# A change to a kernel

A Trainium2 kernel in raw Bass. Each change is traced through the code before it is run; then its result is given, and at the end why.

## The inputs

From the reference program:

~~~python
kernel_name = 'mk_early_fusion_d1_tok_img768_r4_e365ab'
~~~

The reference program's inputs, by name, type and shape:

~~~text
x: float32 [64, 3, 224, 224]
txt: float32 [64, 77, 192]
L0_tok_stem_w: float32 [96, 3, 4, 4]
L0_tok_stem_b: float32 [96]
L0_tok_bn1_g: float32 [96]
L0_tok_bn1_b: float32 [96]
L0_tok_bn1_m: float32 [96]
L0_tok_bn1_v: float32 [96]
L0_tok_off_w: float32 [32, 96, 4, 4]
L0_tok_off_b: float32 [32]
L0_tok_dcn_w: float32 [192, 96, 4, 4]
L0_tok_dcn_b: float32 [192]
L0_tok_bn2_g: float32 [192]
L0_tok_bn2_b: float32 [192]
L0_tok_bn2_m: float32 [192]
L0_tok_bn2_v: float32 [192]
L0_attn_u: float32 [4, 1024, 192]
L0_attn_in_proj_w: float32 [4, 192, 768]
L0_attn_conv_w: float32 [4, 384, 4]
L0_attn_conv_b: float32 [4, 384]
L0_attn_x_proj_w: float32 [4, 384, 44]
L0_attn_dt_proj_w: float32 [4, 12, 384]
L0_attn_dt_proj_b: float32 [4, 384]
L0_attn_A_log: float32 [4, 384, 16]
L0_attn_D: float32 [4, 384]
L0_attn_out_proj_w: float32 [4, 384, 192]
L0_attn_head_w1: float32 [192, 192]
L0_attn_head_b1: float32 [192]
L0_attn_head_w2: float32 [192, 192]
L0_attn_head_b2: float32 [192]
L0_ffn_w1: float32 [768, 192]
L0_ffn_b1: float32 [768]
L0_ffn_w2: float32 [192, 768]
L0_ffn_b2: float32 [192]
~~~

## The kernel

This version passes the check below. Parts that the changes do not touch are left out, as marked.

~~~python
from contextlib import ExitStack
import concourse.bass as bass
from concourse import mybir
ALU = mybir.AluOpType
ACT = mybir.ActivationFunctionType
F32 = mybir.dt.float32
BF16 = mybir.dt.bfloat16
I32 = mybir.dt.int32
U32 = mybir.dt.uint32
EPS = 1e-5
SLOPE = 0.01
D = 192
KLO, KHI = 128, 64
DI = 384
MT = DI // 128
NS = 16
RANK = 12
LAYERS = 4
TXT = 77
GRID = 14
NPOS = GRID * GRID
T = NPOS + TXT
TT = T // 3
CO = 96
HS = 56
TAPS = 16
PIT = HS + 3
NENT = PIT * PIT
QP = NPOS // 2
FH = 768
FM = FH // 128
XDR = 96 + RANK
NY = MT * T
def bcast(ap, parts):
    return ap.unsqueeze(0).to_broadcast([parts] + list(ap.shape))
def program(nc, w, out):
    NB = w["x"].shape[0]
    tab = nc.dram_tensor("tab", [2 * NENT, 4 * CO], F32, kind="Internal").ap()
    h0 = nc.dram_tensor("h0", [NB, T, D], F32, kind="Internal").ap()
    wcd = nc.dram_tensor("wcd", [LAYERS, 128, 6 * DI], F32, kind="Internal").ap()
    pad = nc.dram_tensor("pad", [LAYERS, 128, MT * NS + MT], F32, kind="Internal").ap()
    with ExitStack() as keep:
        sb = lambda n, s, d=F32: keep.enter_context(nc.sbuf_tensor(n, s, d))
# ... lines 44 to 52 left out
def setup(nc, w, c, tab, wcd, pad):
    with ExitStack() as ctx:
        sb = lambda n, s, d=F32: ctx.enter_context(nc.sbuf_tensor(n, s, d))
        sem = lambda n: ctx.enter_context(nc.semaphore(n))
# ... lines 57 to 73 left out
        tot = ctx.enter_context(nc.psum_tensor("tot", [128, 2], F32))
# ... lines 75 to 90 left out
        NZ = 2
# ... lines 92 to 116 left out
        def _(pool):
            nc.gpsimd.memset(zero[:, :], 0.0).then_inc(zeroed, 1)
            nc.gpsimd.memset(b1[:, :], 0.0).then_inc(zeroed, 1)
            nc.gpsimd.memset(m1[:, :], 0.0).then_inc(zeroed, 1)
            nc.gpsimd.memset(c["w1q"][:, :, :], 0.0).then_inc(zeroed, 1)
            nc.gpsimd.memset(c["ones"][:, :], 1.0).then_inc(zeroed, 1)
            nc.gpsimd.memset(onesq[:, :], 1.0).then_inc(zeroed, 1)
        @block.scalar
        def _(act):
            act.wait_ge(step, 2)
            nc.scalar.activation(v1[:, :], v1[:, :], ACT.Sqrt).then_inc(act_step, 1)
            nc.scalar.activation(v2[:, :], v2[:, :], ACT.Sqrt).then_inc(act_step, 1)
            nc.scalar.activation(ab[:, :], c["w1q"][:, :, :].rearrange("p a b -> p (a b)"), ACT.Abs,
                                 accum_out=asum[:, 0:1]).then_inc(act_step, 1)
            act.wait_ge(act_step, 3)
            nc.scalar.activation(ab[:, 0:FM * D], c["w2q"][:, :, :].rearrange("p a b -> p (a b)"), ACT.Abs,
                                 accum_out=asum[:, 1:2]).then_inc(act_step, 1)
            for l in range(LAYERS):
                act.wait_ge(lay_ld, 16 * 10 * (l + 1))
                nc.scalar.activation(pa[:, 0:MT * NS], pa[:, 0:MT * NS], ACT.Exp).then_inc(pa_exp, 1)
        @block.tensor
        def _(pe):
            pe.wait_ge(act_step, 4)
            pe.wait_ge(zeroed, 6)
            nc.tensor.matmul(tot[:, :], onesq[:, :], asum[:, :], start=True, stop=True).then_inc(summed, 1)
# ... lines 142 to 144 left out
            def then(ins):
                n[0] += 1
                ins.then_inc(step, 1)
                dve.wait_ge(step, n[0])
# ... lines 149 to 191 left out
def tokens(nc, w, c, tab, h0, NB):
    with ExitStack() as ctx:
        sb = lambda n, s, d=F32: ctx.enter_context(nc.sbuf_tensor(n, s, d))
        ps = lambda n, s: ctx.enter_context(nc.psum_tensor(n, s, F32))
        sem = lambda n: ctx.enter_context(nc.semaphore(n))
        HR = HS // 2
# ... lines 198 to 201 left out
        G = [sb(f"G{i}", [QP, TAPS, 4, CO]) for i in range(2)]
# ... lines 203 to 234 left out
        PIX = [(0, 5), (5, 5), (10, 4)]
        ROWS = [(0, 8), (8, 8), (16, 8), (24, 4)]
        NCH = len(PIX) + len(ROWS)
        NCV = 2 * NCH
        def walk(eng, head, tail):
            head(0, 0)
            head(1, 1)
            tail(0, 0)
            if NB > 2:
                with eng.Fori(0, (NB - 2) // 2) as i:
                    head(2 * i + 2, 0)
                    tail(2 * i + 1, 1)
                    head(2 * i + 3, 1)
                    tail(2 * i + 2, 0)
            tail(NB - 1, 1)
# ... lines 250 to 299 left out
        def _(pe):
# ... lines 301 to 329 left out
            def tail(b, j):
                for t in range(2):
# ... lines 332 to 343 left out
                    for k in range(TAPS):
                        K = 97 if k == 0 else 96
# ... lines 346 to 351 left out
            def head(b, j):
                n = 0
                for hf in range(2):
                    fills = [(112, ng * CO) for _, ng in PIX] + [(CO, nr * HS) for _, nr in ROWS]
                    for p, cols in fills:
                        act.wait_ge(cv_full, b * NCV + n + 1)
                        nc.scalar.activation(lk[0:p, n % 2, 0:cols], pc[0:p, n % 2, 0:cols], ACT.Copy,
                                             scale=SLOPE).then_inc(cv_leak, 1)
                        n += 1
# ... lines 361 to 376 left out
        def _(dve):
            def head(b, j):
# ... lines 379 to 398 left out
                def then(ins):
                    m[0] += 1
                    ins.then_inc(dstep, 1)
                    dve.wait_ge(dstep, b * 10 + m[0])
# ... lines 403 to 422 left out
                nc.vector.tensor_tensor(wt[j][:, :, 3], r2[:, :, 0], r2[:, :, 1],
                                        ALU.mult).then_inc(idx_done, 1)
            def tail(b, j):
                for t in range(2):
                    dve.wait_ge(g_done[t], (b + 1) * (16 * TAPS))
# ... lines 428 to 433 left out
                    nc.vector.tensor_tensor(g[:, :, 0:2, :], g[:, :, 0:2, :], g[:, :, 2:4, :],
                                            ALU.add).then_inc(ip_step, 1)
                    dve.wait_ge(ip_step, (2 * b + t) * 2 + 2)
                    nc.vector.tensor_tensor(g[:, :, 0, :], g[:, :, 0, :], g[:, :, 1, :],
                                            ALU.add).then_inc(ip_done, 1)
                for t in range(2):
                    dve.wait_ge(dc_leak, 2 * b + t + 1)
# ... lines 441 to 444 left out
NR = 8
AHEAD = 4
HCR = 8
PAIRS = 7
SUMS = PAIRS + 2
FILLS = 12
ONE = 1
def mixer(nc, w, c, h0, wcd, pad, out, NB):
    with ExitStack() as ctx:
        sb = lambda n, s, d=F32: ctx.enter_context(nc.sbuf_tensor(n, s, d))
        ps = lambda n, s: ctx.enter_context(nc.psum_tensor(n, s, F32))
        sem = lambda n: ctx.enter_context(nc.semaphore(n))
        two = lambda n, s, d=F32: [sb(f"{n}{i}", s, d) for i in range(2)]
        NP = NB // 2
        UNITS = 8 * NP
# ... lines 460 to 467 left out
        hw1, hw2 = sb("hw1", [128, 2, D]), sb("hw2", [128, 2, D])
        hb1, fb1 = sb("hb1", [128, 2]), sb("fb1", [128, FM])
        fb2 = sb("fb2", [1, D])
        HI, HT = two("HI", [TT, 3, D]), two("HT", [TT, 3, D])
        OT = sb("OT", [TT, 3, D])
        X0, X1 = two("X0", [128, 276]), two("X1", [128, 277])
        XC, Z, DT, U, YF = (two(n, [128, MT, T]) for n in ("XC", "Z", "DT", "U", "YF"))
        XD = two("XD", [128, T])
        SPL = two("SPL", [96, T], BF16)
        rem, unit = sb("rem", [96, T]), sb("unit", [96, T])
        AB = sb("AB", [128, MT, T])
        tiny, pause, pool_one = sb("tiny", [1, 2]), sb("pause", [1, 4]), sb("pool_one", [1, 1])
# ... lines 480 to 487 left out
        h1 = sb("h1", [128, 2, T])
# ... lines 489 to 493 left out
        pQ = ps("pQ", [128, 2, 512])
# ... lines 495 to 498 left out
        out_st = sem("out_st")
# ... lines 500 to 504 left out
        b_full, c_full, decay, bx_done, scan_done, hc_done, pair_done, y_done = (sem(n) for n in (
            "b_full", "c_full", "decay", "bx_done", "scan_done", "hc_done", "pair_done", "y_done"))
        yf_done, gated = sem("yf_done"), sem("gated")
        q_full, q_act, q_dve = sem("q_full"), sem("q_act"), sem("q_dve")
        f1_done, ot_done, hi_used = sem("f1_done"), sem("ot_done"), sem("hi_used")
# ... lines 510 to 516 left out
        FRONT_LD = 16 * 6
        LN_STEPS = 6
        TURNS = 4
        class Change:
            def __init__(self, pair, before, bank, head, incoming, tail, again):
                self.fills, self.act, self.dve, self.norms, self.nth = before
                self.head, self.incoming, self.tail = head, incoming, tail
                self.pair, self.bank, self.again = pair, bank, again
                self.seq = ""
                self.w1 = self.add("A" * FM, tail is not None)
                self.t1 = self.add("AA", incoming)
                self.h1 = self.add("AA", head is not None)
                self.hd = self.add("DDD", head is not None)
                self.t2 = self.add("AA", head is not None)
                self.w2 = self.add("DDD", tail is not None)
                self.norm2 = self.norms + (1 if incoming else 0)
                self.after = (self.fills + len(self.seq), self.act + self.seq.count("A"), self.dve + self.seq.count("D"),
                              self.norm2 + (0 if head is None else 1), self.nth + (0 if tail is None else 1))
            def add(self, fills, here):
                n = len(self.seq)
                self.seq += fills if here else ""
                return n
            def count(self, n, kind):
                return (self.act if kind == "A" else ONE + self.dve) + self.seq[:n + 1].count(kind)
        FILLS_PAIR, ACTS_PAIR, DVES_PAIR = 2 * (2 + 2 + 3 + 2 + FM + 3), 2 * (2 + 2 + 2 + FM), 2 * (3 + 3)
        def changes(p, incoming):
            before = (FILLS_PAIR * p + TURNS, ACTS_PAIR * p + TURNS, DVES_PAIR * p, 4 * p + 2, 2 * p)
            a = Change(p, before, 0, 0, incoming, None, incoming)
            b = Change(p, a.after, len(a.seq) % 2, 1, incoming, 0, incoming)
            return a, b, Change(p, b.after, (len(a.seq) + len(b.seq)) % 2, None, False, 1, incoming)
        def steps(eng, enter, step, leave):
            enter()
            step(0, 0, 0, 0, False, True, None)
            with eng.Fori(0, LAYERS - 1) as l:
# ... lines 551 to 564 left out
            leave(b, c_)
        XP_FILL = 5
        CONV_AT = {2: (0, 4), 3: (4, 7), 4: (7, 12), 5: (12, 15), 6: (15, 18)}
        LAST_SUMS = {0: 4, 2: 3, 4: 1, 7: 0}
        def pieces(i, late):
            if i <= 7 + late:
                return [i - late] if i > late else []
            return {8: [], 9: [8, 9], 10: [10]}.get(i, [i]) if late else [i]
        SUM_AT = {3: (0,), 5: (2,), 7: (4,), 9: (6,), 12: (8,), 13: (10,), 14: (14,), 15: (12, 15)}
        W2_AT = (9, 11, 13)
        def fbase(u):
            return FILLS * u + 8
        LAST_OUT = fbase(UNITS - 1) + 2
        block = ctx.enter_context(nc.Block())
        @block.sync
        def _(sp):
            sp.wait_ge(zeroed, 7)
            for n, (dst, src) in enumerate(consts):
                sp.dma_start(dst, src).then_inc(const_ld if n < len(consts) - 1 else out_st, 16)
            def load_front(l):
                for dst, src in ((wc[:, :, :].rearrange("p a b -> p (a b)"), wcd[l]),
                                 (wz[:, 0, :], w["in_z"][l, 0:KLO]), (wz[0:KHI, 1, :], w["in_z"][l, KLO:D]),
                                 (xpw[:, :, :], w["xp"][l]), (dtw[96:96 + RANK, :], w["dtw"][l]),
                                 (cdb[:, :], w["cdb"][l])):
                    sp.dma_start(dst, src).then_inc(front_ld, 16)
            def load_h(n, s):
                sp.dma_start(HI[s][:, :, :], h0[n].rearrange("(t q) d -> q t d", q=TT)).then_inc(hi_ld[s], 16)
            def layers(p, u):
                with sp.Fori(0, LAYERS - 1) as l:
                    sp.wait_ge(fr_used, ONE + fbase(8 * p + 2 * l + 1))
                    load_front(l + 1)
                    sp.wait_ge(yf_done, ONE + 8 * p + 2 * l + 1)
                    sp.dma_start(pa[0][:, :], pad[l + 1]).then_inc(pa_ld[0], 16)
                    sp.wait_ge(yf_done, ONE + 8 * p + 2 * l + 2)
                    sp.dma_start(pa[1][:, :], pad[l + 1]).then_inc(pa_ld[1], 16)
                    sp.wait_ge(fr_used, ONE + fbase(8 * p + 2 * l + 2) + 2)
                    sp.dma_start(ow[:, :, :], w["ow"][l + 1]).then_inc(ow_ld, 16)
# ... lines 602 to 607 left out
            if NP > 1:
                with sp.Fori(0, NP - 1) as p:
                    layers(p, 8 * p)
                    for s in range(2):
                        sp.wait_ge(hi_used, 2 * p + s + 1)
                        load_h(2 * p + 2 + s, s)
                    sp.wait_ge(fr_used, ONE + fbase(8 * p + 7))
# ... lines 615 to 621 left out
            layers(NP - 1, UNITS - 8)
            sp.wait_ge(out_st, 16 * (NB + 1))
        @block.gpsimd
        def _(pool):
# ... lines 626 to 628 left out
            nc.gpsimd.memset(dA[:, :, :, :], 0.0).then_inc(zeroed, 1)
            pool.wait_ge(zeroed, 5)
            nc.gpsimd.memset(h1[KHI:KHI + 1, 1, :], 1.0).then_inc(zeroed, 1)
            pool.wait_ge(zeroed, 6)
            nc.gpsimd.memset(unit[:, :], 1.0).then_inc(zeroed, 1)
            pool.wait_ge(zeroed, 7)
            nc.gpsimd.memset(pool_one[:, :], 0.0).then_inc(u_done, ONE)
            def pair(u, j):
                pool.wait_ge(hc_done, ONE + u * NS + 2 * j + 2)
                a, b = (2 * j) % HCR, (2 * j + 1) % HCR
                nc.gpsimd.tensor_tensor(hcr[:, a, :, :], hcr[:, a, :, :], hcr[:, b, :, :], ALU.add).then_inc(pair_done, 1)
                pool.wait_ge(pair_done, u * PAIRS + j + 1)
            def split(u, s):
                hi, x = SPL[s], XD[s]
                n = [0]
                def then(ins):
                    n[0] += 1
                    ins.then_inc(split_step, 1)
                    pool.wait_ge(split_step, u * 5 + n[0])
                pool.wait_ge(fr_used, ONE + (fbase(u - 1) + 2 if not isinstance(u, int) or u else 0) + XP_FILL + 1)
                then(nc.gpsimd.tensor_tensor(hi[:, :], x[0:96, :], unit[:, :], ALU.mult))
                then(nc.gpsimd.tensor_tensor(rem[:, :], x[0:96, :], hi[:, :], ALU.subtract))
                then(nc.gpsimd.tensor_tensor(hi[32:64, :], rem[32:64, :], unit[32:64, :], ALU.mult))
                then(nc.gpsimd.tensor_tensor(hi[64:96, :], rem[64:96, :], unit[64:96, :], ALU.mult))
                then(nc.gpsimd.tensor_tensor(rem[64:96, :], rem[64:96, :], hi[64:96, :], ALU.subtract))
                nc.gpsimd.tensor_tensor(hi[64:96, :], rem[64:96, :], unit[64:96, :], ALU.mult).then_inc(split_done, 1)
                pool.wait_ge(split_done, u + 1)
            def step_size(u, s):
                pool.wait_ge(dt_log, u + 1)
                nc.gpsimd.tensor_tensor(DT[s][:, :, :], DT[s][:, :, :], AB[:, :, :], ALU.add).then_inc(dt_done, 1)
                pool.wait_ge(dt_done, u + 1)
                nc.gpsimd.tensor_tensor(U[s][:, :, :], DT[s][:, :, :], XC[s][:, :, :], ALU.mult).then_inc(u_done, 1)
                pool.wait_ge(u_done, ONE + u + 1)
            def gate(v, s):
                pool.wait_ge(yf_done, ONE + v + 1)
                pool.wait_ge(silu_z, v + 1)
                nc.gpsimd.tensor_tensor(YF[s][:, :, :], YF[s][:, :, :], Z[s][:, :, :], ALU.mult).then_inc(gated, 1)
                pool.wait_ge(gated, v + 1)
            def enter():
                pool.wait_ge(u_done, ONE)
                split(0, 0)
                step_size(0, 0)
            def step(u, s, p, l, has_out, has_front, ch):
                if has_out:
                    gate(u - 1, 1 - s)
                for j in range(PAIRS):
                    if has_front and j == 5:
                        split(u + 1, 1 - s)
                    if has_front and j == 6:
                        step_size(u + 1, 1 - s)
                    pair(u, j)
            steps(pool, enter, step, lambda b, c_: gate(UNITS - 1, 1))
        @block.tensor
        def _(pe):
            pe.wait_ge(const_ld, 16 * (len(consts) - 1))
            pe.wait_ge(out_st, 16)
            pe.wait_ge(zeroed, 7)
            def fill_free(f, n):
                pe.wait_ge(fr_used, ONE + f + n - 1)
            def out_mm(v, f, s, n):
                if n == 0:
                    pe.wait_ge(gated, v + 1)
                fill_free(f, n)
                for k in range(MT):
                    mm = nc.tensor.matmul(pF[:, n, 0:T], ow[:, k, n * 128:(n + 1) * 128], YF[s][:, k, :],
                                          start=(k == 0), stop=(k == MT - 1))
                mm.then_inc(fr_full, 1)
            def conv_mm(f, s, k):
                m, j = k // 6, k % 6
                if j == 0 and (not isinstance(f, int) or f + m):
                    fill_free(f, m)
                rhs = X0[s][:, j:j + T] if j < 4 else X1[s][:, 3 - 2 * (j - 4):3 - 2 * (j - 4) + T]
                mm = nc.tensor.matmul(pF[:, m % 2, 0:T], wc[:, j, m * 128:(m + 1) * 128], rhs,
                                      start=(j == 0), stop=(j == 5))
                if j == 5:
                    mm.then_inc(fr_full, 1)
            def z_mm(f, s, m, n):
                fill_free(f, n)
                o = pF[:, n % 2, 0:T]
                nc.tensor.matmul(o, wz[:, 0, m * 128:(m + 1) * 128], X0[s][:, 3:3 + T], start=True, stop=False)
                nc.tensor.matmul(o, wz[0:KHI, 1, m * 128:(m + 1) * 128], X1[s][0:KHI, 3:3 + T],
                                 start=False, stop=True).then_inc(fr_full, 1)
            def xp_mm(u, f, s, n):
                pe.wait_ge(silu_x, u + 1)
                fill_free(f, n)
                for k in range(MT):
                    mm = nc.tensor.matmul(pF[0:XDR, n % 2, 0:T], xpw[:, k, :], XC[s][:, k, :],
                                          start=(k == 0), stop=(k == MT - 1))
                mm.then_inc(fr_full, 1)
            def dt_mm(f, s, m, n):
                pe.wait_ge(fr_used, ONE + f + XP_FILL + 1)
                fill_free(f, n)
                nc.tensor.matmul(pF[:, n % 2, 0:T], dtw[96:96 + RANK, m * 128:(m + 1) * 128],
                                 XD[s][96:96 + RANK, :], start=True, stop=True).then_inc(fr_full, 1)
            def front_mm(u, f, s, i):
                for k in range(*CONV_AT.get(i, (0, 0))):
# ... lines 725 to 738 left out
            def b_mm(u, s, i):
                pe.wait_ge(bx_done, ONE + u * NS + i)
                nc.tensor.matmul(pB[:, 0:T], sel[:, i, :], SPL[s][:, :], start=True, stop=True).then_inc(b_full, 1)
            def c_mm(u, s, i):
                pe.wait_ge(hc_done, ONE + u * NS + i)
                nc.tensor.matmul(pC[:, 0:T], sel[:, NS + i, :], SPL[s][:, :], start=True, stop=True).then_inc(c_full, 1)
            def y_mm(u, i):
                if i < 2 * PAIRS:
                    pe.wait_ge(pair_done, u * PAIRS + i // 2 + 1)
                else:
                    pe.wait_ge(hc_done, ONE + u * NS + i + 1)
                if i == 0:
                    pe.wait_ge(yf_done, ONE + u)
                y = hcr[:, i % HCR, :, :].rearrange("p m t -> p (m t)")
                nc.tensor.matmul(pY[:, 0:512], ident[:, :], y[:, 0:512], start=(i == 0), stop=(i == NS - 1))
                nc.tensor.matmul(pY[:, 512:NY], ident[:, :], y[:, 512:NY], start=(i == 0),
                                 stop=(i == NS - 1)).then_inc(y_done, 1)
            def q_free(ch, n):
                if n >= 2:
                    k = ch.seq[n - 2]
                    pe.wait_ge(q_act if k == "A" else q_dve, ch.count(n - 2, k))
                else:
                    pe.wait_ge(q_act, ch.act)
                    pe.wait_ge(q_dve, ONE + ch.dve)
            def transposes(bank):
                for h in range(2):
                    for t in range(3):
                        mm = nc.tensor.transpose(pQ[:, (bank + h) % 2, t * TT:(t + 1) * TT],
                                                 xn[:, t, h * 128:(h + 1) * 128], ident[0:TT, 0:TT])
                    mm.then_inc(q_full, 1)
            def ffn_hidden(ch, i):
                if i < FM // 2:
                    for m in range(2 * i, 2 * i + 2):
                        q_free(ch, ch.w1 + m)
                        o = pQ[:, (ch.w1 + m + ch.bank) % 2, 0:T]
                        nc.tensor.matmul(o, c["w1q"][:, 0, m * 128:(m + 1) * 128], xf[:, 0, :], start=True, stop=False)
                        nc.tensor.matmul(o, c["w1q"][0:KHI, 1, m * 128:(m + 1) * 128], xf[0:KHI, 1, :],
                                         start=False, stop=True).then_inc(q_full, 1)
            def change(ch, i, out_base):
                bank = lambda n: (n + ch.bank) % 2
                if ch.incoming and i == 2:
                    pe.wait_ge(xn_done, ch.norms + 1)
                    q_free(ch, ch.t1)
                    q_free(ch, ch.t1 + 1)
                    transposes(bank(ch.t1))
                if ch.head is not None and i == 3:
                    pe.wait_ge(fr_used, ONE + out_base + 2)
                    for m in range(2):
                        R, n = (KLO, KHI)[m], ch.h1 + m
                        q_free(ch, n)
                        o = pQ[0:R, bank(n), 0:T]
                        nc.tensor.matmul(o, hw1[:, 0, m * 128:m * 128 + R], xh[:, 0, :], start=True, stop=False)
                        nc.tensor.matmul(o, hw1[0:KHI, 1, m * 128:m * 128 + R], xh[0:KHI, 1, :],
                                         start=False, stop=True).then_inc(q_full, 1)
                if ch.head is not None and i == 4:
                    pe.wait_ge(q_act, ch.count(ch.h1 + 1, "A"))
                    for k in range(3):
                        n = ch.hd + k
                        q_free(ch, n)
                        o = pQ[0:TT, bank(n), 0:D]
                        nc.tensor.matmul(o, h1[:, 0, k * TT:(k + 1) * TT], hw2[:, 0, :], start=True, stop=False)
                        nc.tensor.matmul(o, h1[0:KHI + 1, 1, k * TT:(k + 1) * TT], hw2[0:KHI + 1, 1, :],
                                         start=False, stop=True).then_inc(q_full, 1)
                if ch.head is not None and i == 8:
                    pe.wait_ge(xn_done, ch.norm2 + 1)
                    q_free(ch, ch.t2)
                    q_free(ch, ch.t2 + 1)
                    transposes(bank(ch.t2))
                if ch.tail is not None and i in W2_AT:
                    k = W2_AT.index(i)
                    pe.wait_ge(f1_done, ch.nth + 1)
                    n = ch.w2 + k
                    q_free(ch, n)
                    o = pQ[0:TT, bank(n), 0:D]
                    for m in range(FM):
                        nc.tensor.matmul(o, f1[:, m, k * TT:(k + 1) * TT], c["w2q"][:, m, :], start=(m == 0), stop=False)
                    nc.tensor.matmul(o, c["ones"][:, 0:TT], fb2[:, :], start=False, stop=True).then_inc(q_full, 1)
            def step(u, s, p, l, has_out, has_front, ch):
                f, o = fbase(u), 1 - s
                for i in range(NS):
                    if i == NS - 2 and has_front:
                        pe.wait_ge(split_done, u + 2)
                    if i < NS - 1:
                        c_mm(u, s, i + 1)
                    elif has_front:
                        c_mm(u + 1, o, 0)
                    if i < NS - 2:
                        b_mm(u, s, i + 2)
                    elif has_front:
                        b_mm(u + 1, o, i - (NS - 2))
                    for k in SUM_AT.get(i, ()):
                        y_mm(u, k)
                    if ch is not None and ch.tail is not None:
                        ffn_hidden(ch, i)
                    if has_out and i < 2:
                        if i == 0:
                            pe.wait_ge(ow_ld, 16 * (4 * p + l + (0 if has_front else UNITS // 2)))
                        out_mm(u - 1, f, o, i)
                    if ch is not None:
                        change(ch, i, f)
                    late = 1 if ch is not None and ch.incoming else 0
                    if has_front:
                        if i == 2 + late:
                            pe.wait_ge(front_ld, FRONT_LD * (4 * p + l + 1))
                            if late:
                                pe.wait_ge(q_act, ch.count(ch.t1 + 1, "A"))
                            elif has_out:
                                pe.wait_ge(fr_used, ONE + f + 2)
                            else:
                                pe.wait_ge(q_act, 4)
                        for k in pieces(i, late):
                            front_mm(u + 1, f + 2, o, k)
# ... lines 851 to 864 left out
            def leave(b, c_):
                f = LAST_OUT
                for n in range(2):
                    out_mm(UNITS - 1, f, 1, n)
                for ch in (b, c_):
                    for i in range(NS):
                        ffn_hidden(ch, i)
                        change(ch, i, f)
            steps(pe, enter, step, leave)
        @block.scalar
        def _(act):
            act.wait_ge(const_ld, 16 * (len(consts) - 1))
            act.wait_ge(zeroed, 7)
            nc.scalar.activation(tiny[:, 1:2], c["ones"][:, 0:1], ACT.Copy).then_inc(fr_used, ONE)
            def evac_head(f):
                for m in range(2):
                    R = (KLO, KHI)[m]
                    act.wait_ge(fr_full, f + m + 1)
                    nc.scalar.activation(xh[0:R, m, :], pF[0:R, m, 0:T], ACT.Copy).then_inc(fr_used, 1)
            def evac_out(f, s):
                act.wait_ge(fr_full, f + 1)
                nc.scalar.activation(X0[s][:, 3:3 + T], pF[:, 0, 0:T], ACT.Copy).then_inc(fr_used, 1)
                act.wait_ge(fr_full, f + 2)
                nc.scalar.activation(X1[s][0:KHI, 3:3 + T], pF[0:KHI, 1, 0:T], ACT.Copy)
                nc.scalar.activation(X1[s][KHI:128, 4:4 + T], pF[KHI:128, 1, 0:T], ACT.Copy).then_inc(fr_used, 1)
            def decays(u, s, i, fresh=False):
                if not fresh:
                    act.wait_ge(scan_done, u * NS + i - (NR - 1))
                for m in range(MT):
                    a = nc.scalar.activation(dA[:, i % NR, m, 1:T], DT[s][:, m, 1:T], ACT.Exp,
                                             scale=pa[s][:, m * NS + i:m * NS + i + 1])
                a.then_inc(decay, 1)
            def z_evac(f, s, m, n):
                act.wait_ge(fr_full, f + n + 1)
                nc.scalar.activation(Z[s][:, m, :], pF[:, n % 2, 0:T], ACT.Copy).then_inc(fr_used, 1)
            def gate_silu(s, f):
                act.wait_ge(fr_used, ONE + f)
                nc.scalar.activation(Z[s][:, :, :], Z[s][:, :, :], ACT.Silu).then_inc(silu_z, 1)
            def log_exp_table():
                act.preload_act_table_set("natural_log_exp_and_others")
            def dt_evac(f, s, m, n):
                act.wait_ge(fr_full, f + n + 1)
                b = cdb[:, MT + m:MT + m + 1]
                nc.scalar.activation(AB[:, m, :], pF[:, n % 2, 0:T], ACT.Abs, bias=b)
                nc.scalar.activation(DT[s][:, m, :], pF[:, n % 2, 0:T], ACT.Relu, bias=b).then_inc(fr_used, 1)
# ... lines 910 to 937 left out
            def rstd(g):
                act.wait_ge(ln_var, g + 1)
                nc.scalar.activation(lg[:, :], var[:, :], ACT.Ln).then_inc(ln_log, 1)
                act.wait_ge(ln_log, g + 1)
                nc.scalar.activation(rs[:, :], lg[:, :], ACT.Exp, scale=-0.5).then_inc(ln_exp, 1)
            def take_x(fills, s, b):
                act.wait_ge(q_full, fills + 1)
                nc.scalar.activation(X0[s][:, 3:3 + T], pQ[:, b, 0:T], ACT.Copy).then_inc(q_act, 1)
                act.wait_ge(q_full, fills + 2)
                nc.scalar.activation(X1[s][0:KHI, 3:3 + T], pQ[0:KHI, 1 - b, 0:T], ACT.Copy)
                nc.scalar.activation(X1[s][KHI:128, 4:4 + T], pQ[KHI:128, 1 - b, 0:T], ACT.Copy).then_inc(q_act, 1)
            def change(ch, i):
                bank = lambda n: (n + ch.bank) % 2
                if ch.tail is not None and i < FM // 2:
                    for m in range(2 * i, 2 * i + 2):
                        n = ch.w1 + m
                        act.wait_ge(q_full, ch.fills + n + 1)
                        nc.scalar.activation(f1[:, m, :], pQ[:, bank(n), 0:T], ACT.Identity,
                                             bias=fb1[:, m:m + 1]).then_inc(q_act, 1)
                if ch.tail is not None and i == 4:
                    act.wait_ge(q_act, ch.count(ch.w1 + FM - 1, "A"))
                    nc.scalar.activation(f1[:, :, :], f1[:, :, :], ACT.Gelu).then_inc(f1_done, 1)
                    log_exp_table()
                if ch.incoming and i == 0:
                    rstd(ch.norms)
                if ch.incoming and i == 2:
                    take_x(ch.fills + ch.t1, ch.head, bank(ch.t1))
                if ch.head is not None:
                    if i == 3:
                        for m in range(2):
                            R, n = (KLO, KHI)[m], ch.h1 + m
                            act.wait_ge(q_full, ch.fills + n + 1)
                            nc.scalar.activation(h1[0:R, m, :], pQ[0:R, bank(n), 0:T], ACT.Relu,
                                                 bias=hb1[0:R, m:m + 1]).then_inc(q_act, 1)
                    if i == 6:
                        rstd(ch.norm2)
                    if i == 9:
                        for m in range(2):
                            R, n = (KLO, KHI)[m], ch.t2 + m
                            act.wait_ge(q_full, ch.fills + n + 1)
                            nc.scalar.activation(xf[0:R, m, :], pQ[0:R, bank(n), 0:T], ACT.Copy).then_inc(q_act, 1)
                if ch.tail is not None and i == NS - 1:
                    act.wait_ge(ot_done, ch.nth + 1)
                    act.dma_start(out[ch.nth].rearrange("(t q) d -> q t d", q=TT), OT[:, :, :]).then_inc(out_st, 16)
            def step(u, s, p, l, has_out, has_front, ch):
                f, o = fbase(u), 1 - s
                for i in range(NS):
                    if i < NS - AHEAD:
                        decays(u, s, i + AHEAD, fresh=isinstance(u, int) and u == 0 and i + AHEAD < NR)
                    elif has_front:
                        if i == NS - AHEAD:
                            act.wait_ge(pa_ld[o], 16 * (4 * p + l + 1))
                        else:
                            act.wait_ge(dt_done, u + 2)
                            for k in {13: (0,), 14: (1, 2), 15: (3,)}[i]:
                                decays(u + 1, o, k)
                    if i == 1 and has_out:
                        evac_out(f, o) if ch is None or ch.head is None else evac_head(f)
                    if ch is not None:
                        change(ch, i)
                    if has_front:
                        if i == 4:
                            act.wait_ge(front_ld, FRONT_LD * (4 * p + l + 1))
                        for k in pieces(i, 1 if ch is not None and ch.incoming else 0):
                            front(u + 1, f + 2, o, k, True)
                    elif i == 8:
                        gate_silu(s, f)
                        log_exp_table()
            def enter():
                log_exp_table()
                for s in range(2):
                    rstd(s)
                    take_x(2 * s, s, 0)
                act.wait_ge(front_ld, FRONT_LD)
                for i in range(NS):
                    front(0, 0, 0, i, False)
                act.wait_ge(dt_done, 1)
                act.wait_ge(pa_ld[0], 16)
                for i in range(AHEAD):
                    decays(0, 0, i, fresh=True)
            def leave(b, c_):
                evac_head(LAST_OUT)
                for ch in (b, c_):
                    for i in range(NS):
                        change(ch, i)
            steps(act, enter, step, leave)
        @block.vector
        def _(dve):
            dve.wait_ge(zeroed, 7)
            for n, q in enumerate((bx_done, hc_done, yf_done, q_dve)):
                nc.vector.memset(pause[:, n:n + 1], 0.0).then_inc(q, ONE)
            def then(ins, g, n):
                ins.then_inc(ln_step, 1)
                dve.wait_ge(ln_step, g * LN_STEPS + n)
            def moments(src, g):
                for t in range(3):
                    last = nc.vector.bn_stats(st6[:, t, :], src[:, t, :])
                then(last, g, 1)
                nc.vector.memset(nt[:, :], 0.0)
                for t in range(3):
                    last = nc.vector.bn_aggr(mv[:, t, :], st6[:, t, :])
                then(last, g, 2)
                nc.vector.tensor_scalar(var[:, :], mv[:, :, 1], EPS, None, ALU.add).then_inc(ln_var, 1)
            def normalize(src, g):
                dve.wait_ge(ln_exp, g + 1)
                then(nc.vector.tensor_tensor(nt[:, :], rs[:, :], rs[:, :], ALU.mult), g, 3)
                then(nc.vector.tensor_tensor(nt[:, :], nt[:, :], var[:, :], ALU.mult), g, 4)
                then(nc.vector.tensor_scalar(nt[:, :], nt[:, :], -0.5, 1.5, ALU.mult, ALU.add), g, 5)
                then(nc.vector.tensor_tensor(rs[:, :], rs[:, :], nt[:, :], ALU.mult), g, 6)
                for t in range(3):
                    nc.vector.tensor_scalar(xn[:, t, 0:D], src[:, t, :], mv[:, t, 0:1], rs[:, t:t + 1],
                                            ALU.subtract, ALU.mult)
                    last = nc.vector.tensor_scalar(xn[:, t, D:256], src[:, t, KLO:D], mv[:, t, 0:1], rs[:, t:t + 1],
                                                   ALU.subtract, ALU.mult)
                last.then_inc(xn_done, 1)
            def bx_op(u, s, i):
                dve.wait_ge(b_full, u * NS + i + 1)
                nc.vector.tensor_tensor(bx[:, i % 2, :, :], U[s][:, :, :],
                                        pB[:, 0:T].unsqueeze(1).to_broadcast([128, MT, T]),
                                        ALU.mult).then_inc(bx_done, 1)
            def scan_op(u, s, i):
                dve.wait_ge(decay, u * NS + i + 1)
                dve.wait_ge(bx_done, ONE + u * NS + i + 1)
                flat = lambda t: t[:, :, :].rearrange("p m t -> p (m t)")
                nc.vector.tensor_tensor_scan(flat(hh[:, i % 2, :, :]), flat(dA[:, i % NR, :, :]),
                                             flat(bx[:, i % 2, :, :]), 0.0, ALU.mult, ALU.add).then_inc(scan_done, 1)
            def hc_op(u, s, i):
                dve.wait_ge(c_full, u * NS + i + 1)
                dve.wait_ge(scan_done, u * NS + i + 1)
                if i >= HCR and i % 2 == 0:
                    dve.wait_ge(y_done, u * SUMS + (i - HCR) // 2 + 1)
                elif i in LAST_SUMS and (not isinstance(u, int) or u):
                    dve.wait_ge(y_done, u * SUMS - LAST_SUMS[i])
                nc.vector.tensor_tensor(hcr[:, i % HCR, :, :], hh[:, i % 2, :, :],
                                        pC[:, 0:T].unsqueeze(1).to_broadcast([128, MT, T]),
                                        ALU.mult).then_inc(hc_done, 1)
            def yf_op(v, s):
                dve.wait_ge(y_done, (v + 1) * SUMS)
                for m in range(MT):
                    last = nc.vector.scalar_tensor_tensor(out=YF[s][:, m, :], in0=XC[s][:, m, :],
                                                          scalar=pa[s][:, MT * NS + m:MT * NS + m + 1],
                                                          in1=pY[:, m * T:(m + 1) * T], op0=ALU.mult, op1=ALU.add)
                last.then_inc(yf_done, 1)
            def change(ch, i):
                s, q, bank = ch.head, ch.tail, lambda n: (n + ch.bank) % 2
                if ch.incoming and i == 0:
                    dve.wait_ge(hi_ld[s], 16 * (ch.pair + 2))
                    moments(HI[s], ch.norms)
                if ch.incoming and i == 1:
                    normalize(HI[s], ch.norms)
                if s is not None and i == 5:
                    for k in range(3):
                        n = ch.hd + k
                        dve.wait_ge(q_full, ch.fills + n + 1)
                        nc.vector.tensor_tensor(HT[s][:, k, :], pQ[0:TT, bank(n), 0:D], HT[s][:, k, :],
                                                ALU.add).then_inc(q_dve, 1)
                    dve.wait_ge(q_dve, ch.count(ch.hd + 2, "D"))
                    moments(HT[s], ch.norm2)
                if s is not None and i == 7:
                    dve.wait_ge(q_full, ch.fills + ch.t1 + (2 if ch.incoming else 0))
                    normalize(HT[s], ch.norm2)
                if q is not None and i - 1 in W2_AT:
                    k = W2_AT.index(i - 1)
                    if k == 0:
                        dve.wait_ge(out_st, 16 * (ch.nth + 1))
                    n = ch.w2 + k
                    dve.wait_ge(q_full, ch.fills + n + 1)
                    nc.vector.tensor_tensor(OT[:, k, :], pQ[0:TT, bank(n), 0:D], HT[q][:, k, :],
                                            ALU.add).then_inc(q_dve, 1)
                    if k == 2:
                        dve.wait_ge(q_dve, ch.count(n, "D"))
                        if ch.again:
                            nc.vector.tensor_copy(HT[q][:, :, :], HI[q][:, :, :]).then_inc(hi_used, 1)
                        nc.vector.memset(pause[:, q:q + 1], 0.0).then_inc(ot_done, 1)
            def step(u, s, p, l, has_out, has_front, ch):
                o = 1 - s
                for i in range(NS):
                    scan_op(u, s, i)
                    if i < NS - 1:
                        bx_op(u, s, i + 1)
                    elif has_front:
                        dve.wait_ge(u_done, ONE + u + 2)
                        bx_op(u + 1, o, 0)
                    hc_op(u, s, i)
                    if i == 0 and has_out:
                        yf_op(u - 1, o)
                    if ch is not None:
                        change(ch, i)
            def enter():
                for s in range(2):
                    dve.wait_ge(hi_ld[s], 16)
                    if s:
                        dve.wait_ge(q_full, 2)
                    moments(HI[s], s)
                    normalize(HI[s], s)
                    nc.vector.tensor_copy(HT[s][:, :, :], HI[s][:, :, :]).then_inc(hi_used, 1)
                dve.wait_ge(u_done, ONE + 1)
                bx_op(0, 0, 0)
            def leave(b, c_):
                yf_op(UNITS - 1, 1)
                for ch in (b, c_):
                    for i in range(NS):
                        change(ch, i)
# ... lines 1141 to 1171 left out
    col = lambda v: v.reshape(LAYERS, MT, 128).transpose(0, 2, 1)
# ... lines 1173 to 1185 left out
def kernel(**inputs):
# ... lines 1187 to 1191 left out
    w = {k: nc.dram_tensor(f"in_{k}", v.shape, mybir.dt.from_np(v.dtype), kind="ExternalInput").ap()
         for k, v in arrays.items()}
    NB = arrays["x"].shape[0]
    out = nc.dram_tensor("out_0", [NB, T, D], F32, kind="ExternalOutput").ap()
# ... lines 1196 to 1199 left out
~~~

## The check

Each version is built for the chip and then run in the instruction-level simulator with its race detector on. The run must end, and the outputs must be finite and agree with the reference within bounds. A version can fail by a data race, a semaphore race, a deadlock, NaN or inf, wrong values, a read of memory that it has not written, or a refusal by the build. The simulator fills memory that was never written with NaN and refuses most reads of bytes that still belong to an earlier tile. The race detector takes semaphore waits and drains, with what follows from them, as order. Queue order serves between TensorE's matmuls and transposes, except in the row-tile case below; on another engine it does not order a compute instruction's write after an earlier compute instruction's read, whatever the distance. It also counts as data races, when nothing orders them, two engines on one PSUM bank and 32-partition quadrant, reads included; two matmuls from different row tiles of one tiling mode into one bank and quadrant; and two Pool instructions in which different Q7 cores both read or both write the same 16 partitions, the cores being counted from each operand's start partition. A wait on an engine's compute instruction covers its earlier compute instructions. Most reads of SBUF or PSUM bytes last written under another tensor's name are refused, padding included.

## Change 1, to the kernel above

~~~diff
--- before.py
+++ after.py
@@ -571,7 +571,7 @@
                 return [i - late] if i > late else []
             return {8: [], 9: [8, 9], 10: [10]}.get(i, [i]) if late else [i]
         SUM_AT = {3: (0,), 5: (2,), 7: (4,), 9: (6,), 12: (8,), 13: (10,), 14: (14,), 15: (12, 15)}
-        W2_AT = (9, 11, 13)
+        W2_AT = (10, 11, 13)
         def fbase(u):
             return FILLS * u + 8
         LAST_OUT = fbase(UNITS - 1) + 2
@@ -637,7 +637,8 @@
                 pool.wait_ge(hc_done, ONE + u * NS + 2 * j + 2)
                 a, b = (2 * j) % HCR, (2 * j + 1) % HCR
                 nc.gpsimd.tensor_tensor(hcr[:, a, :, :], hcr[:, a, :, :], hcr[:, b, :, :], ALU.add).then_inc(pair_done, 1)
-                pool.wait_ge(pair_done, u * PAIRS + j + 1)
+                if j < PAIRS - 1:
+                    pool.wait_ge(pair_done, u * PAIRS + j + 1)
             def split(u, s):
                 hi, x = SPL[s], XD[s]
                 n = [0]
@@ -660,6 +661,7 @@
                 nc.gpsimd.tensor_tensor(U[s][:, :, :], DT[s][:, :, :], XC[s][:, :, :], ALU.mult).then_inc(u_done, 1)
                 pool.wait_ge(u_done, ONE + u + 1)
             def gate(v, s):
+                pool.wait_ge(pair_done, (v + 1) * PAIRS)
                 pool.wait_ge(yf_done, ONE + v + 1)
                 pool.wait_ge(silu_z, v + 1)
                 nc.gpsimd.tensor_tensor(YF[s][:, :, :], YF[s][:, :, :], Z[s][:, :, :], ALU.mult).then_inc(gated, 1)
@@ -799,7 +801,7 @@
                         nc.tensor.matmul(o, h1[:, 0, k * TT:(k + 1) * TT], hw2[:, 0, :], start=True, stop=False)
                         nc.tensor.matmul(o, h1[0:KHI + 1, 1, k * TT:(k + 1) * TT], hw2[0:KHI + 1, 1, :],
                                          start=False, stop=True).then_inc(q_full, 1)
-                if ch.head is not None and i == 8:
+                if ch.head is not None and i == 9:
                     pe.wait_ge(xn_done, ch.norm2 + 1)
                     q_free(ch, ch.t2)
                     q_free(ch, ch.t2 + 1)
@@ -969,9 +971,9 @@
                             act.wait_ge(q_full, ch.fills + n + 1)
                             nc.scalar.activation(h1[0:R, m, :], pQ[0:R, bank(n), 0:T], ACT.Relu,
                                                  bias=hb1[0:R, m:m + 1]).then_inc(q_act, 1)
-                    if i == 6:
+                    if i == 7:
                         rstd(ch.norm2)
-                    if i == 9:
+                    if i == 10:
                         for m in range(2):
                             R, n = (KLO, KHI)[m], ch.t2 + m
                             act.wait_ge(q_full, ch.fills + n + 1)
@@ -1085,7 +1087,7 @@
                     moments(HI[s], ch.norms)
                 if ch.incoming and i == 1:
                     normalize(HI[s], ch.norms)
-                if s is not None and i == 5:
+                if s is not None and i == 6:
                     for k in range(3):
                         n = ch.hd + k
                         dve.wait_ge(q_full, ch.fills + n + 1)
@@ -1093,7 +1095,7 @@
                                                 ALU.add).then_inc(q_dve, 1)
                     dve.wait_ge(q_dve, ch.count(ch.hd + 2, "D"))
                     moments(HT[s], ch.norm2)
-                if s is not None and i == 7:
+                if s is not None and i == 8:
                     dve.wait_ge(q_full, ch.fills + ch.t1 + (2 if ch.incoming else 0))
                     normalize(HT[s], ch.norm2)
                 if q is not None and i - 1 in W2_AT:
~~~

### Trace

1. The hunks in the diff's order.
   - `W2_AT` becomes `(10, 11, 13)`. PE issues the first w2 fill at i=10, and DVE evacuates at i=11, 12, 14. It touches pQ, `f1`, `OT`, q_full, q_dve.
   - `pair`: the trailing wait on pair_done is skipped for j=6. It touches `hcr` slots 4 and 5.
   - `gate`: gains `pool.wait_ge(pair_done, (v + 1) * PAIRS)`.
   - PE `change`: the t2 transposes go from i=8 to 9 (`xn`, pQ, q_full).
   - ACT `change`: `rstd(ch.norm2)` goes from i=6 to 7, and the t2 evacuation into `xf` from 9 to 10.
   - DVE `change`: the hd adds and `moments(HT)` go from i=5 to 6, and `normalize(HT)` from 7 to 8.

2. Fill order. `Change` lays out seq as w1 (6 A), t1 (AA), h1 (AA), hd (DDD), t2 (AA), w2 (DDD). For change b with incoming true, w1=0..5, t1=6,7, h1=8,9, hd=10..12, t2=13,14, w2=15..17. PE issues w1 at i=0..2, t1 at 2, h1 at 3, hd at 4, t2 at 9, and w2 at 10, 11, 13. That is seq order, so the q_full numbers and `bank(n)` still describe the real fills. If t2 had come behind a w2, the order would have broken; it does not. ACT consumes w1, t1, h1, t2 (i=10) in order. DVE consumes hd (i=6), then w2 (11, 12, 14). The A and D counts hold.

3. Does PE at i=9 block for ever on t2? `pe.wait_ge(xn_done, ch.norm2 + 1)` needs DVE's normalize at i=8. At i=9 PE first ran `c_mm(u, s, 10)`, which waits `hc_done >= ONE + u*16 + 10`, so hc 0..9. DVE issues hc 9 in its step 9, after the step-8 normalize, so that wait adds little. The q_free waits for fills 13 and 14 look at fills 11 and 12, type D, evacuated at DVE i=6.

4. Backward from DVE i=8. Normalize waits ln_exp from ACT i=7. ACT there waits ln_var from DVE i=6. DVE i=6 waits q_full for hd, from PE i=4. PE i=4 waits q_act for h1, from ACT i=3.
   - DVE reaching i=8 also needs scan 8 (decay 9, issued at ACT i=4), bx 9 (`b_mm` at PE i=7) and c 8 (PE i=7).
   - PE i=7 needs hc 7, which DVE step 7 supplies; DVE step 7 now holds no change work.
   - ACT i=7 is preceded by decays: at i=7 index 11 waits scan_done for 4 scans past index 0, scans 0..4 in all, done at DVE i=4.

   The order hd(4), add(6), rstd(7), normalize(8), transpose(9), evacuate(10) is acyclic.

5. Is PE i=10 waiting on ACT i=10 a cycle? Fill 15's q_free waits for fill 13, type A: `q_act` at `ch.count(13, "A")`, from ACT's `xf` copy at i=10. Before that copy ACT runs decay 14, waiting for scans 0..7 − that index needs checking: `u*NS + i - (NR - 1)` with i=14 gives u*16+7, so scans 0..6, long done. The copy waits q_full 13 and 14 from PE i=9.
   - New here: ACT also finishes its i=9 front pieces ([8, 9] when late) first. PE's `pieces(9, 1)` issues matching pieces 8 and 9 at the end of its i=9, before i=10. Both lists come from the same function, and PE's own step-9 waits come before the i=10 fill.
   - `front` and part of `front_mm` are left out, so the exact fill per piece is not visible; nothing printed makes ACT piece 9 need PE piece 10.
   - DVE and Pool behind it: DVE i=10 needs c 10 (PE i=9) and b 11 (PE i=9). `c_mm(11)` at PE i=10 is issued ahead of the w2 fill, so DVE i=11 reaches `change` and waits only there.

6. Remaining w2 fills. Fill 16 at i=11 needs fill 14, ACT i=10. Fill 17 at i=13 needs fill 15, DVE i=11. DVE's k=1 at i=12 waits a fill from PE i=11, whose scan-side needs are hc 11 and bx 12. k=2 at i=14 waits PE i=13, whose `c_mm(14)` needs hc 13. `ot_done` comes at DVE i=14, and ACT waits for it at i=15. At PE i=13 `y_mm(u, 10)` needs six pairs; Pool's pair 5 needs hc 0..11 plus the split after ACT's xp evacuation. Neither needs a w2 fill.

7. Data hazards of the moved accesses.
   - `xn`: DVE rewrites it after `q_full, ch.fills + ch.t1 + 2`, which orders it after the t1 transposes.
   - `mv`, `st6`: `moments` at i=6 rewrites what normalize at i=1 (`mv`) and `bn_aggr` at i=0 (`st6`) read. DVE queue order gives no write-after-read, but the wait on q_full for hd follows the t1 transposes, and those waited on xn_done, carried by the last normalize instruction. That wait still precedes `moments`.
   - `rs`: ACT's rewrite at i=7 waits ln_var, whose DVE instruction follows those reads.
   - `xf`: the ACT write at i=10 waits a t2 q_full, and PE finishes matmuls in program order, per the Trainium skill on TensorE, so the w1 readers of `xf` are done. The next change's w1 reads `xf` after `pe.wait_ge(q_act, ch.act)`, which includes the t2 copies.
   - `f1`: its last reader is now PE i=13 as before, and the next writer waits a later q_full.

8. PSUM. Each pQ bank is refilled only after `q_free` on the fill two back; the first two of a change wait for all prior A and D counts. The alternating bank holds across changes because b's bank is `len(a.seq) % 2`. Moving i values leaves this untouched.

9. Pool pair. j=6 writes slot 12 % 8 = 4 and reads 4, 5. After it, `step` ends; the next step with has_out starts with `gate(u - 1, 1 - s)`, so the moved wait lands immediately after. Value: step u ends at u*7+7, and gate(u) waits (u+1)*7. For u=0 that is 7; for u=5 it is 42; for UNITS-1, `leave` calls `gate(UNITS - 1, 1)` and waits UNITS*7. No off-by-one.

10. `steps` is partly left out. If some later step had has_out false, would a missing wait bite? Its next instruction touching pair state is pair 0, slots 0, 1, disjoint from 4, 5. The next Pool write of slot 4 (pair 2) waits hc_done for hc 4. In `hc_op`, `LAST_SUMS[4]` = 1 waits y_done for all but one sum of the previous unit. `SUM_AT[15]` is (12, 15), so sum 12 is the last but one and is covered; it waits pair_done u*7+7. The chain Pool→PE→DVE→Pool orders it. The same engine's increments arrive one after another, with pair 0 of the next unit not able to meet an earlier target.

11. Elsewhere: in `leave`, PE, ACT and DVE each run `change` for i=0..15 in turn. The order 4, 6, 7, 8, 9, 10 and 10→11 is the same and acyclic there too. Activation table: in a change with a tail, rstd at i=7 uses Ln and Exp after `log_exp_table()` at i=4; decays need Exp anyway. No new operands, shapes or allocations arise.

12. Weighing. The riskiest new access is the first w2 fill at PE i=10, waiting for ACT's copy of the same step; `pieces` giving PE and ACT the same step-9 list, plus `c_mm` ahead of it, closes it on the printed lines. The dropped Pool wait is restored at the head of `gate`. All rescheduled consumers stay in fill order. The forecast is a pass, with residual doubt only from the unprinted front code.

Verdict before the run: it passes the check (chance of passing: 90 in 100).

### Result

The version deadlocked.

~~~text
DeadlockException: Deadlock detected!
simulate(): machine quiescent with 30 timeline(s) still parked — deadlock:
  Core 0: PE waits for DVE, DVE waits for PE.
  The program has branches, so an instruction said to be still to come may never run.
  Core 0: PE is stuck at I-4721 (Matmult, kernel.py:801): q_dve (Sem165) is 1 and must be >= 2. DVE I-9130 (TensorTenso
~~~

## Trying a fix

PE is stuck at line 801, the first hd matmul, because `q_dve` is 1 and must be >= 2; the DVE part of the message is cut. In `change`, PE issues all three hd fills at i=4. For k=2, `q_free` looks two fills back, at hd fill 0, and needs `ONE + 0 + 1` = 2. The change moved that add from DVE i=5 to `i == 6`. DVE step 6 first runs `bx_op(u, s, 7)`, which needs `b_mm(7)`; PE issues that only at i=5. DVE likely waits there. A repair must put `b_mm(7)` before the hd block. Moving the PE block to i=5 does so and keeps the add at DVE i=6; restoring DVE i=5 would undo part of the shift. The w2 fills already keep this distance of one.

~~~diff
--- before.py
+++ after.py
@@ -793,5 +793,5 @@
                         nc.tensor.matmul(o, hw1[0:KHI, 1, m * 128:m * 128 + R], xh[0:KHI, 1, :],
                                          start=False, stop=True).then_inc(q_full, 1)
-                if ch.head is not None and i == 4:
+                if ch.head is not None and i == 5:
                     pe.wait_ge(q_act, ch.count(ch.h1 + 1, "A"))
                     for k in range(3):
~~~

At PE i=5, `c_mm(6)` and `b_mm(7)` precede the hd fills, so DVE can finish scan 6, `bx_op` 7 and hc 6 and then free hd fill 0. Seq order stays h1, hd, t2, w2, and no count moves. ACT i=7 still gets `ln_var` from DVE i=6. The risk is in unprinted front code: the w2 fill at PE i=10 now waits for ACT's copy behind its step-9 pieces. That weighs less than the printed order that holds. Chance of passing: 88 in 100.

The patched version passed the check.

The run confirms that moving PE's hd block to i=5 ends the deadlock; the patched version was not run on a chip. The patch cures the fault and gives up only the earlier issue of the hd fills. "A repair must put `b_mm(7)` before the hd block" is too strong: fills k=0 and 1 look back at h1, kind "A", so by the printed lines moving k=2 alone would do, and so would returning the add to DVE i=5; neither was run. The try's diagnosis is also short by one need: before its add, DVE step 6 runs `hc_op` 6, which needs c 6, and PE issues that too only at i=5.

## Why change 1 failed

The rule is that whatever frees a buffer must not itself need work queued behind the wait for that buffer. It comes from the two-back lookup in `q_free` and PE's program order. Before the change DVE's add stood at i=5 and needed b 6 and c 5, which PE issues at i=4 ahead of `change`. A chip would hang too (not run): the Trainium skill's hang guide lists unsatisfiable semaphore waits as a cause.

The trace in hindsight. Step 4 went wrong. It took "PE i=4" as one event, listing only the `q_act` wait for h1, and called the chain acyclic. The loop `for k in range(3)` also runs `q_free(ch, n)` for each fill.

Step 4 did list DVE's scan needs for i=8 but never for i=6. Step 8 stated the two-back rule and closed with "Moving i values leaves this untouched"; that covers bank safety, not progress. Step 3 applied `q_free` to t2 only. Writing k=2 out with `ch.seq` and the `i + 2` in `b_mm(u, s, i + 2)` would have shown the cycle.

A small miscount in step 4: decay 11 waits for u*16+4, which is scans 0..3, not 0..4. Step 11's claim about `leave` holds, as no scan work runs there. The doubt in step 12 about the front code pointed away from the fault, which lay in printed lines; the w2 fill at PE i=10 that it weighed as riskiest is unchanged in the patched version, which passed.

To carry over. When a consumer moves later in an interleaved pipeline, or its producer earlier, expand each producer loop fill by fill, find the fill whose buffer-free wait names that consumer, and check that nothing the consumer's engine needs before it stands behind that wait, directly or through another engine.
